# A change to a kernel

A Trainium2 kernel in Tile for eight cores. Each change is traced through the code before it is run; then its result is given, and at the end why.

## The inputs

From the reference program:

~~~python
kernel_name = 'mk_adaln_d1_jaxref_r8_0be8da'
~~~

The reference program's inputs, by name, type and shape, before any split over the cores:

~~~text
L0_attn_x: bfloat16 [8, 512, 128]
L0_attn_pre_norm_w: bfloat16 [128]
L0_attn_conv_w: bfloat16 [128, 1, 4]
L0_attn_conv_b: bfloat16 [128]
L0_attn_w_a: bfloat16 [128, 128]
L0_attn_w_i: bfloat16 [128, 128]
L0_attn_w_v: bfloat16 [128, 128]
L0_attn_out_proj_w: bfloat16 [128, 128]
L0_attn_decay_bias: bfloat16 [128]
L0_attn_ffn_norm_w: bfloat16 [128]
L0_attn_w_gate_up: bfloat16 [1024, 128]
L0_attn_w_down: bfloat16 [128, 512]
L0_ffn_gamma: bfloat16 [128]
L0_ffn_beta: bfloat16 [128]
L0_ffn_Wr: bfloat16 [128, 8]
L0_ffn_br: bfloat16 [8]
L0_ffn_W1: bfloat16 [8, 128, 512]
L0_ffn_b1: bfloat16 [8, 512]
L0_ffn_W2: bfloat16 [8, 512, 128]
L0_ffn_b2: bfloat16 [8, 128]
L0_c: bfloat16 [8, 128]
L0_wmod: bfloat16 [128, 768]
~~~

## The kernel

This version passes the check below.

~~~python
from contextlib import ExitStack
from concourse import mybir
from concourse.masks import make_identity
from concourse.replica_groups import PhysicalAddress, get_dma_mask_from_physical, logical_to_physical_core_id
F32 = mybir.dt.float32
BF = mybir.dt.bfloat16
ALU = mybir.AluOpType
ACT = mybir.ActivationFunctionType
AX = mybir.AxisListType
ET = mybir.EngineType
ALL = ("core_a", "core_b", "hbm")
LNEXP = "natural_log_exp_and_others"
def input_shard_spec():
    return {"L0_attn_x": (ALL, None, None), "L0_c": (ALL, None)}
def kernel(tc, ins, outs):
    nc = tc.nc
    pe, act, dve, pool, sp = nc.tensor, nc.scalar, nc.vector, nc.gpsimd, nc.sync
    out = outs[0]
    g = lambda k: ins[k][(slice(None),) * len(ins[k].shape)]
    with ExitStack() as es:
        sb = es.enter_context(tc.sbuf_pool(name="sb", bufs=1))
        ps = es.enter_context(tc.psum_pool(name="ps", bufs=1))
        def S(shape, dt, name):
            return sb.tile(shape, dt, name=name)
        def bank(tag, bufs, shape=(128, 512), dt=F32):
            return ps.tile(list(shape), dt, name=tag, tag=tag, bufs=bufs)
        W = lambda: bank("w", 4)
        TR = lambda: bank("tr", 1, (128, 512), BF)
        HV = lambda t_, h: t_[:, 256 * h:256 * h + 256]
        es.enter_context(tc.manual_schedule(engines={ET.PE, ET.Activation, ET.DVE, ET.Pool, ET.SP}))
        def load(t_, src):
            sp.dma_start(out=t_, in_=src)
        def col(k):
            t_ = S([128, 1], BF, "c_" + k)
            src = g(k)
            load(t_[:], src.rearrange("a d -> d a") if len(src.shape) == 2 else src.rearrange("(d a) -> d a", a=1))
            return t_
        x_sb = S([128, 2, 2, 128], BF, "x_sb")
        xv = g("L0_attn_x")[0].rearrange("(h p j) d -> p h j d", p=128, j=2)
        load(x_sb[:, 0], xv[:, 0])
        load(x_sb[:, 1], xv[:, 1])
        cT = col("L0_c")
        wmod = S([128, 768], BF, "wmod")
        load(wmod[:, 0:256], g("L0_wmod")[:, 0:256])
        wq = S([128, 3, 128], BF, "wq")
        for i, k in enumerate(["L0_attn_w_v", "L0_attn_w_a", "L0_attn_w_i"]):
            load(wq[:, i, :], g(k))
        load(wmod[:, 256:768], g("L0_wmod")[:, 256:768])
        cw = S([128, 4], BF, "cw")
        load(cw[:], g("L0_attn_conv_w").rearrange("d a k -> d (a k)"))
        pnw = col("L0_attn_pre_norm_w")
        cvb = col("L0_attn_conv_b")
        dcb = col("L0_attn_decay_bias")
        wo = S([128, 128], BF, "wo")
        load(wo[:], g("L0_attn_out_proj_w"))
        wgu = S([128, 2, 4, 128], BF, "wgu")
        load(wgu[:], g("L0_attn_w_gate_up").rearrange("(h p c) d -> p h c d", h=2, c=4))
        fnw = col("L0_attn_ffn_norm_w")
        wd = S([128, 128, 4], BF, "wd")
        load(wd[:], g("L0_attn_w_down").rearrange("d (p c) -> d p c", c=4))
        w1 = S([128, 8, 128, 4], BF, "w1")
        w2 = S([128, 8, 4, 128], BF, "w2")
        b1 = S([128, 8, 4], BF, "b1")
        def load_w2(lo, hi):
            load(w2[:, lo:hi], g("L0_ffn_W2")[lo:hi].rearrange("e (p c) h -> p e c h", c=4))
        def load_w1(lo, hi):
            load(w1[:, lo:hi], g("L0_ffn_W1")[lo:hi].rearrange("e d (p c) -> d e p c", c=4))
        load_w2(0, 2)
        load(b1[:], g("L0_ffn_b1").rearrange("e (p c) -> p e c", c=4))
        bet = col("L0_ffn_beta")
        load_w1(0, 4)
        load_w1(4, 8)
        load_w2(2, 4)
        load_w2(4, 8)
        gam = col("L0_ffn_gamma")
        wr = S([128, 8], BF, "wr")
        load(wr[:], g("L0_ffn_Wr"))
        b2 = S([8, 128], BF, "b2")
        load(b2[:], g("L0_ffn_b2"))
        br = S([128, 8], BF, "br")
        load(br[:], g("L0_ffn_br").rearrange("(a e) -> a e", a=1).to_broadcast([128, 8]))
        act.preload_act_table_set(LNEXP)
        om = S([128, 128], BF, "om")
        dve.memset(om[:], 1.0 / 128)
        junk = S([128, 512], BF, "junk")
        dve.memset(junk[:], 0.0)
        ident = S([128, 128], BF, "ident")
        make_identity(nc, ident[:])
        identf = S([128, 128], F32, "identf")
        pool.tensor_copy(identf[:], ident[:])
        eln = S([128, 1], F32, "eln")
        dve.memset(eln[:], 1e-5)
        erm = S([128, 1], F32, "erm")
        dve.memset(erm[:], 1e-6)
        hnT = S([128, 515], BF, "hnT")
        dve.memset(hnT[:, 0:3], 0.0)
        tmask = S([32, 4], F32, "tmask")
        ones1 = S([1, 128], BF, "ones1")
        dve.memset(ones1[:], 1.0)
        onesc = S([128, 256], F32, "onesc")
        pool.memset(onesc[:], 1.0)
        dve.reduce_sum(tmask[:], identf[0:32, 0:32].rearrange("p (t e) -> p t e", t=4), axis=AX.X)
        rb1 = S([128, 8, 4], BF, "rb1")
        pieces = [(0, 2), (2, 4)]
        every = [S([128, 8, 128 * (b - a)], BF, f"every{a}") for a, b in pieces]
        osb = lambda t: next(ev[:, 0, 128 * (t - a):128 * (t - a) + 128] for ev, (a, b) in zip(every, pieces) if a <= t < b)
        for ev in every:
            pool.memset(ev[:, 1:8], 0.0)
        def warm(n, cols=256):
            t_ = bank("jk", 1)
            for _ in range(n):
                pe.matmul(t_[:, 0:cols], om[:], junk[:, 0:cols], start=True, stop=True)
        warm(12)
        xs = lambda h, j: x_sb[:, h, j, :]
        mv = S([128, 2, 2, 2], F32, "mv")
        st = S([128, 2, 2, 6], F32, "st")
        lnv = S([128, 2, 2], F32, "lnv")
        rs = S([128, 2, 2], F32, "rs")
        z = S([128, 2, 2, 128], F32, "z")
        ce_ = S([128, 1], F32, "ce_")
        sc_ = S([128, 1], BF, "sc_")
        mod = S([128, 6], F32, "mod")
        sa, ca, ga, sb_, cb, gb = [mod[:, i:i + 1] for i in range(6)]
        def stats(h):
            for j in range(2):
                dve.bn_stats(st[:, h, j, :], xs(h, j))
            for j in range(2):
                dve.bn_aggr(mv[:, h, j, :], st[:, h, j, :])
        def rstd(h):
            act.activation(lnv[:, h], mv[:, h, :, 1], ACT.Ln, bias=eln[:])
            act.activation(rs[:, h], lnv[:, h], ACT.Exp, scale=-0.5)
        hT = S([128, 512], F32, "hT")
        hb = S([128, 512], BF, "hb")
        sq = S([128, 512], BF, "sq")
        lnr = S([128, 512], F32, "lnr")
        R = S([128, 512], F32, "R")
        tj = lambda ap: ap.rearrange("d (p j) -> d j p", j=2)
        zps = [None, None]
        def znorm(h, j):
            dve.tensor_scalar(z[:, h, j], xs(h, j), mv[:, h, j, 0:1], rs[:, h, j:j + 1], op0=ALU.subtract, op1=ALU.mult)
        def ztr(h):
            zps[h] = W()
            for j in range(2):
                pe.transpose(zps[h][:, j * 128:(j + 1) * 128], z[:, h, j], identf[:])
        def hmod(h):
            dve.tensor_scalar(tj(HV(hT, h)), zps[h][:, 0:256].rearrange("d (j p) -> d j p", j=2), ca, sa, op0=ALU.mult, op1=ALU.add)
        def rms(h, src, dst, eps, lnt, Rt):
            mp_ = W()
            pe.matmul(mp_[:, 0:256], om[:], HV(dst, h), start=True, stop=True)
            act.activation(HV(lnt, h), mp_[:, 0:256], ACT.Ln, bias=eps[:])
            act.activation(HV(Rt, h), HV(lnt, h), ACT.Exp, scale=-0.5)
        stats(0)
        stats(1)
        act.activation(lnv[:, 0], mv[:, 0, :, 1], ACT.Ln, bias=eln[:])
        act.activation(ce_[:], cT[:], ACT.Exp, scale=-1.0)
        act.activation(rs[:, 0], lnv[:, 0], ACT.Exp, scale=-0.5)
        rstd(1)
        dve.tensor_scalar(ce_[:], ce_[:], 1.0, None, op0=ALU.add)
        znorm(0, 0)
        dve.reciprocal(ce_[:], ce_[:])
        znorm(0, 1)
        dve.tensor_tensor(sc_[:], ce_[:], cT[:], op=ALU.mult)
        znorm(1, 0)
        znorm(1, 1)
        xT = S([128, 512], BF, "xT")
        xtp = ps.tile([128, 512], BF, name="xo", tag="xo", bufs=2)
        for h in range(2):
            for j in range(2):
                pe.transpose(xtp[:, 256 * h + 128 * j:256 * h + 128 * j + 128], xs(h, j), ident[:])
        mp = W()
        mpb = bank("xo", 2)
        def modcol(i, o):
            one = i in (1, 4)
            pe.matmul(o, wmod[:, 128 * i:128 * i + 128], sc_[:], start=True, stop=not one)
            if one:
                pe.matmul(o, ones1[:], ones1[:, 0:1], start=False, stop=True)
        ztr(0)
        for i in range(2):
            modcol(i, mp[:, i:i + 1])
        dve.tensor_copy(mod[:, 0:2], mp[:, 0:2])
        wqp = TR()
        for j in range(3):
            pe.transpose(wqp[:, j * 128:(j + 1) * 128], wq[:, j, :], ident[:])
        ztr(1)
        hmod(0)
        hmod(1)
        for i in range(2, 6):
            modcol(i, mpb[:, i:i + 1])
        warm(5)
        wqT = S([128, 3, 128], BF, "wqT")
        act.copy(xT[:].rearrange("d (h p j) -> d h j p", h=2, j=2), xtp[:].rearrange("d (h j p) -> d h j p", h=2, j=2))
        act.copy(wqT[:].rearrange("p a b -> p (a b)"), wqp[:, 0:384])
        act.activation(HV(sq, 0), HV(hT, 0), ACT.Square)
        act.activation(HV(sq, 1), HV(hT, 1), ACT.Square)
        mp_ = [W(), W()]
        for h in range(2):
            pe.matmul(mp_[h][:, 0:256], om[:], HV(sq, h), start=True, stop=True)
            warm(2)
        act.activation(HV(lnr, 0), mp_[0][:, 0:256], ACT.Ln, bias=erm[:])
        act.activation(HV(lnr, 1), mp_[1][:, 0:256], ACT.Ln, bias=erm[:])
        act.activation(HV(R, 0), HV(lnr, 0), ACT.Exp, scale=-0.5)
        act.activation(HV(R, 1), HV(lnr, 1), ACT.Exp, scale=-0.5)
        act.preload_act_table_set("sigmoid_and_others")
        scw = S([128, 4], F32, "scw")
        dve.tensor_tensor(scw[:], cw[:], pnw[:].to_broadcast([128, 4]), op=ALU.mult)
        wk = S([128, 4, 3, 128], BF, "wk")
        def taps(k):
            dve.tensor_scalar(wk[:, k].rearrange("p a b -> p (a b)"), wqT[:].rearrange("p a b -> p (a b)"), scw[:, k:k + 1], None, op0=ALU.mult)
        dve.tensor_copy(mod[:, 2:6], mpb[:, 2:6])
        for k in range(4):
            taps(k)
        woT = S([128, 3, 128], BF, "woT")
        wot0 = bank("tr", 1)
        pe.matmul(wot0[:, 0:128], wo[:], ident[:], start=True, stop=True)
        dve.tensor_copy(woT[:, 0], wot0[:, 0:128])
        bias = S([128, 3], F32, "bias")
        bp = W()
        for j in range(3):
            pe.matmul(bp[:, j:j + 1], wqT[:, j, :], cvb[:], start=True, stop=True)
        warm(3)
        for h in range(2):
            dve.tensor_tensor(hnT[:, 3 + 256 * h:259 + 256 * h], HV(hT, h), HV(R, h), op=ALU.mult)
        Cm = S([128, 128], BF, "Cm")
        pool.tensor_tensor(Cm[:], ident[:], om[:], op=ALU.subtract)
        for h in range(2):
            pool.tensor_copy(HV(hb, h), HV(hT, h))
        sgn = S([128, 2], F32, "sgn")
        m2 = mod[:, 2:6:3]
        pool.tensor_scalar(sgn[:], m2, 0.0, 2.0, op0=ALU.is_ge, op1=ALU.mult)
        pool.tensor_scalar(sgn[:], sgn[:], -1.0, None, op0=ALU.add)
        pool.tensor_tensor(m2, m2, sgn[:], op=ALU.mult)
        pool.tensor_scalar(m2, m2, 0.25, None, op0=ALU.max)
        pool.tensor_tensor(m2, m2, sgn[:], op=ALU.mult)
        gbc = S([128, 2, 128], BF, "gbc")
        gs = S([128, 2], F32, "gs")
        pool.tensor_copy(gs[:, 0:1], gb)
        pool.tensor_tensor(gs[:, 1:2], gb, sb_, op=ALU.mult)
        gc = S([128, 1], F32, "gc")
        pool.tensor_tensor(gc[:], gb, cb, op=ALU.mult)
        sbc = S([128, 1], BF, "sbc")
        pool.tensor_copy(sbc[:], sb_)
        fnwf = S([128, 1], F32, "fnwf")
        pool.tensor_copy(fnwf[:], fnw[:])
        gamf = S([128, 1], F32, "gamf")
        betB = S([128, 128], BF, "betB")
        b1f = S([128, 8, 4], F32, "b1f")
        dga = S([128, 128], BF, "dga")
        dgaC = S([128, 128], BF, "dgaC")
        dve.tensor_copy(bias[:], bp[:, 0:3])
        dve.tensor_tensor(bias[:, 1:2], bias[:, 1:2], dcb[:], op=ALU.add)
        dve.tensor_scalar(dga[:], ident[:], ga, None, op0=ALU.mult)
        dve.tensor_scalar(dgaC[:], Cm[:], ga, None, op0=ALU.mult)
        dve.tensor_copy(gbc[:], gs[:].unsqueeze(2).to_broadcast([128, 2, 128]))
        a = S([128, 512], F32, "a")
        ig = S([128, 512], F32, "ig")
        iv = S([128, 512], F32, "iv")
        a2 = S([128, 512], F32, "a2")
        def gate(h, j, q, c0=0):
            for k in range(4):
                pe.matmul(q[:, c0:c0 + 256], wk[:, k, j, :], hnT[:, k + 256 * h:k + 256 * h + 256], start=(k == 0), stop=(k == 3))
            return q
        qa0 = gate(0, 1, W())
        qa1 = gate(1, 1, W())
        qi0 = gate(0, 2, W())
        qi1 = gate(1, 2, W())
        gp = bank("xo", 2)
        pe.matmul(gp[:, 0:128], gbc[:, 0], ident[:], start=True, stop=True)
        pe.matmul(gp[:, 128:256], gbc[:, 1], ident[:], start=True, stop=True)
        pe.matmul(gp[:, 256:257], Cm[:], sbc[:], start=True, stop=True)
        wop = bank("xo", 2)
        qv = bank("tr", 1)
        for h in range(2):
            gate(h, 0, qv, 256 * h)
        pe.matmul(wop[:, 0:128], wo[:], dgaC[:], start=True, stop=True)
        pe.matmul(wop[:, 128:256], wo[:], dga[:], start=True, stop=True)
        gpa = S([128, 257], BF, "gpa")
        gbb, sgb = gpa[:, 0:128], gpa[:, 128:256]
        csb = S([128, 1], F32, "csb")
        act.activation(HV(a, 0), qa0[:, 0:256], ACT.Sigmoid, bias=bias[:, 1:2])
        act.activation(HV(a, 1), qa1[:, 0:256], ACT.Sigmoid, bias=bias[:, 1:2])
        act.activation(HV(ig, 0), qi0[:, 0:256], ACT.Sigmoid, bias=bias[:, 2:3])
        act.activation(HV(ig, 1), qi1[:, 0:256], ACT.Sigmoid, bias=bias[:, 2:3])
        act.copy(gpa[:], gp[:, 0:257])
        act.copy(csb[:], gp[:, 256:257])
        act.preload_act_table_set("sqrt_and_others")
        ac = S([128, 512], F32, "ac")
        cd = S([128, 512], F32, "cd")
        w = S([128, 512], F32, "w_")
        s_ = S([128, 512], F32, "s_")
        rec = S([128, 512], BF, "rec")
        def decay(h):
            for n in range(4):
                if h == 0 and n % 2 == 0:
                    dve.tensor_scalar(HV(ac, n // 2), HV(a, n // 2), 1e-10, None, op0=ALU.max)
                c0 = 256 * h + 64 * n
                dve.tensor_tensor_scan(cd[:, c0:c0 + 64], ac[:, c0:c0 + 64], onesc[:, 0:64], 1e10, op0=ALU.mult, op1=ALU.mult)
        decay(0)
        decay(1)
        for h in range(2):
            pool.tensor_tensor(HV(a2, h), HV(a, h), HV(a, h), op=ALU.mult)
        for h in range(2):
            dve.scalar_tensor_tensor(HV(iv, h), HV(qv, h), bias[:, 0:1], HV(ig, h), op0=ALU.add, op1=ALU.mult)
        wguT = S([128, 2, 4, 128], BF, "wguT")
        wdT = S([128, 4, 128], BF, "wdT")
        wdTc = S([128, 4, 128], BF, "wdTc")
        wgp = [ps.tile([128, 512], BF, name="w", tag="w", bufs=4), ps.tile([128, 512], BF, name="xo", tag="xo", bufs=2)]
        wdp = bank("tr", 1)
        for hf in range(2):
            for c in range(4):
                pe.transpose(wgp[hf][:, c * 128:(c + 1) * 128], wgu[:, hf, c, :], ident[:])
        warm(4)
        for c in range(4):
            pe.matmul(wdp[:, c * 128:(c + 1) * 128], wd[:, :, c], dgaC[:], start=True, stop=True)
        for h in range(2):
            act.activation(HV(w, h), HV(a2, h), ACT.Sqrt, scale=-1.0, bias=1.0)
        act.copy(woT[:, 1:3].rearrange("p a b -> p (a b)"), wop[:, 0:256])
        act.copy(wdTc[:].rearrange("p a b -> p (a b)"), wdp[:])
        for h in range(2):
            dve.scalar_tensor_tensor(HV(cd, h), HV(cd, h), 1.0, HV(iv, h), op0=ALU.min, op1=ALU.mult)
        for h in range(2):
            dve.scalar_tensor_tensor(HV(s_, h), HV(w, h), 1e-4, HV(cd, h), op0=ALU.max, op1=ALU.mult)
        dve.tensor_tensor_scan(HV(rec, 0), HV(ac, 0), HV(s_, 0), 0.0, op0=ALU.mult, op1=ALU.add)
        dve.tensor_tensor_scan(HV(rec, 1), HV(ac, 1), HV(s_, 1), rec[:, 255:256], op0=ALU.mult, op1=ALU.add)
        Mcb = S([128, 128], BF, "Mcb")
        w2g = S([128, 8, 4, 128], BF, "w2g")
        def scale_w2(es):
            for e in es:
                pool.tensor_tensor(w2g[:, e], w2[:, e], gbb.unsqueeze(1).to_broadcast([128, 4, 128]), op=ALU.mult)
        scale_w2(range(1))
        pool.tensor_copy(betB[:], bet[:].to_broadcast([128, 128]))
        pool.tensor_scalar(rb1[:], b1[:], 0.0, None, op0=ALU.max)
        scale_w2(range(1, 6))
        pool.tensor_copy(gamf[:], gam[:])
        sq2 = S([128, 512], BF, "sq2")
        hn2T = S([128, 512], BF, "hn2T")
        x1s, m2, xos = [], [], []
        def xo_pre(h):
            xo = bank("xo", 2)
            xos.append(xo)
            pe.matmul(xo[:, 0:256], dgaC[:], HV(hb, h), start=True, stop=False)
            pe.matmul(xo[:, 0:256], Cm[:], HV(xT, h), start=False, stop=False)
            pe.matmul(xo[:, 0:256], woT[:, 1], HV(rec, h), start=False, stop=False)
        tk = lambda ap, h, j: tj(HV(ap, h))[:, j, :]
        bs = [None]
        def bs_mm(h, lhs, rhs, stop=False):
            for j in range(2):
                t = 2 * h + j
                pe.matmul(bs[0][:, t * 128:(t + 1) * 128], lhs(j), rhs(j), start=False, stop=stop)
        for h in range(2):
            x1s.append(W())
            m2.append(W())
            pe.matmul(x1s[h][:, 0:256], ident[:], HV(hb, h), start=True, stop=False)
        b1ps = bank("jk", 1)
        b1v = b1ps[:, 0:32].rearrange("p (a b) -> p a b", a=8)
        pe.matmul(b1v, ident[:], b1[:], start=True, stop=False)
        def b1mm(es):
            for e in es:
                for c in range(4):
                    pe.matmul(b1v[:, e, c:c + 1], w1[:, e, :, c], bet[:], start=False, stop=False)
        b1mm(range(5))
        wdp2 = bank("tr", 1)
        for c in range(4):
            pe.matmul(wdp2[:, c * 128:(c + 1) * 128], wd[:, :, c], dga[:], start=True, stop=True)
        b1mm(range(5, 6))
        act.copy(wdT[:].rearrange("p a b -> p (a b)"), wdp2[:])
        pe.matmul(x1s[0][:, 0:256], woT[:, 0], HV(rec, 0), start=False, stop=True)
        ces = [(e, c) for e in range(8) for c in range(4)]
        cp = bank("tr", 1)
        def cemm(n):
            for _ in range(n):
                e, c = ces.pop(0)
                pe.matmul(cp[:, e:e + 1], w2g[:, e, c, :], rb1[:, e, c:c + 1], start=(c == 0), stop=(c == 3))
        rt = S([128, 4], F32, "rt")
        x1c = S([128, 512], F32, "x1c")
        def rms2_stats(h):
            for c in range(2):
                k = 256 * h + 128 * c
                pe.matmul(m2[h][:, c:c + 1], sq2[:, k:k + 128], om[:, 0:1], start=True, stop=True)
            act.copy(HV(x1c, h), x1s[h][:, 0:256])
            act.activation(rt[:, 2 * h:2 * h + 2], m2[h][:, 0:2], ACT.Sqrt, bias=erm[:])
        def rms2_rows(h):
            dve.reciprocal(rt[:, 2 * h:2 * h + 2], rt[:, 2 * h:2 * h + 2])
            for c in range(2):
                pe.matmul(m2[h][:, 256 + 128 * c:384 + 128 * c], rt[:, 2 * h + c:2 * h + c + 1].to_broadcast([128, 128]), identf[:], start=True, stop=True)
        def rms2_apply(h):
            dve.tensor_tensor(HV(hn2T, h), HV(x1c, h), m2[h][:, 256:512], op=ALU.mult)
        act.activation(HV(sq2, 0), x1s[0][:, 0:256], ACT.Square)
        b1mm(range(6, 8))
        pe.matmul(b1ps[:, 0:32], ones1[:], junk[0:1, 0:32], start=False, stop=True)
        rms2_stats(0)
        act.copy(b1f[:], b1v)
        pe.matmul(x1s[1][:, 0:256], woT[:, 0], HV(rec, 1), start=False, stop=True)
        act.activation(HV(sq2, 1), x1s[1][:, 0:256], ACT.Square)
        xo_pre(0)
        rms2_stats(1)
        act.preload_act_table_set("silu_and_others")
        def wgu_ev(h):
            dve.tensor_scalar(wguT[:, h].rearrange("p a b -> p (a b)"), wgp[h][:], fnwf[:], None, op0=ALU.mult)
        wgu_ev(0)
        rms2_rows(0)
        wgu_ev(1)
        rms2_rows(1)
        rms2_apply(0)
        rms2_apply(1)
        dgc = S([128, 128], BF, "dgc")
        dve.tensor_scalar(dgc[:], ident[:], gc[:], None, op0=ALU.mult)
        dve.tensor_scalar(Mcb[:], Cm[:], cb, None, op0=ALU.mult)
        av = S([128, 4, 512], BF, "av")
        xcb = S([128, 512], BF, "xcb")
        sq3 = S([128, 512], BF, "sq3")
        lnr3 = S([128, 512], F32, "lnr3")
        R3 = S([128, 512], F32, "R3")
        zb = S([128, 512], BF, "zb")
        sq4 = S([128, 512], BF, "sq4")
        lnr4 = S([128, 512], F32, "lnr4")
        R4 = S([128, 512], F32, "R4")
        xnT = S([128, 512], BF, "xnT")
        hc, hd, m3, m4 = xos, [None, None], [None, None], [None, None]
        def b2_m3(h):
            m3[h] = W()
            pe.matmul(m3[h][:, 0:256], om[:], HV(sq3, h), start=True, stop=True)
        def b2_exp3(h):
            act.activation(HV(lnr3, h), m3[h][:, 0:256], ACT.Ln, bias=eln[:])
            act.activation(HV(R3, h), HV(lnr3, h), ACT.Exp, scale=-0.5)
        def b2_z(h):
            dve.tensor_tensor(HV(zb, h), hc[h][:, 0:256], HV(R3, h), op=ALU.mult)
            hd[h] = W()
            pe.matmul(hd[h][:, 0:256], Mcb[:], HV(zb, h), start=True, stop=True)
        def b2_m4(h):
            m4[h] = W()
            pe.matmul(m4[h][:, 0:256], om[:], HV(sq4, h), start=True, stop=True)
        def b2_exp4(h):
            act.activation(HV(lnr4, h), m4[h][:, 0:256], ACT.Ln, bias=eln[:])
            act.activation(HV(R4, h), HV(lnr4, h), ACT.Exp, scale=-0.5)
        slp = S([128, 2, 256], F32, "slp")
        def glu(h, c):
            gp = W()
            pe.matmul(gp[:, 0:256], wguT[:, 0, c, :], HV(hn2T, h), start=True, stop=True)
            pe.matmul(gp[:, 256:512], wguT[:, 1, c, :], HV(hn2T, h), start=True, stop=True)
            if (h, c) == (0, 0):
                act.activation(slp[:, 0], gp[:, 0:256], ACT.Silu)
                return gp
            sl = sb.tile([128, 256], F32, name="sl", tag="sl", bufs=4)
            act.activation(sl[:], gp[:, 0:256], ACT.Silu)
            if (h, c) == (1, 3):
                for k in range(4):
                    pe.matmul(xos[0][:, 0:256], wdTc[:, k, :], HV(av[:, k], 0), start=False, stop=(k == 3))
                dve.tensor_copy(HV(xcb, 0), xos[0][:, 0:256])
                dve.tensor_tensor(HV(sq3, 0), HV(xcb, 0), HV(xcb, 0), op=ALU.mult)
                b2_m3(0)
            dve.tensor_tensor(HV(av[:, c], h), sl[:], gp[:, 256:512], op=ALU.mult)
        gp0 = glu(0, 0)
        glu(0, 1)
        act.copy(slp[:, 1], gp0[:, 256:512])
        pool.tensor_tensor(HV(av[:, 0], 0), slp[:, 0], slp[:, 1], op=ALU.mult)
        glu(0, 2)
        glu(0, 3)
        glu(1, 0)
        xo_pre(1)
        glu(1, 1)
        cemm(4)
        glu(1, 2)
        cemm(4)
        glu(1, 3)
        bs[0] = bank("jk", 1)
        pe.matmul(bs[0][:].rearrange("p (a b) -> p a b", a=4), om[:], sgb.unsqueeze(1).to_broadcast([128, 4, 128]), start=True, stop=False)
        for h in range(2):
            bs_mm(h, lambda j: ident[:], lambda j: xs(h, j))
        scale_w2(range(6, 8))
        act.preload_act_table_set(LNEXP)
        def bs_av(h, c0, c1):
            for c in range(c0, c1):
                bs_mm(h, lambda j: tk(av[:, c], h, j), lambda j: wdT[:, c, :])
        for c in range(4):
            pe.matmul(xos[1][:, 0:256], wdTc[:, c, :], HV(av[:, c], 1), start=False, stop=(c == 3))
        bs_av(0, 0, 4)
        dve.tensor_copy(HV(xcb, 1), hc[1][:, 0:256])
        dve.tensor_tensor(HV(sq3, 1), HV(xcb, 1), HV(xcb, 1), op=ALU.mult)
        b2_m3(1)
        pe.matmul(cp[:, 48:56], betB[:], wr[:], start=True, stop=True)
        for h in range(2):
            bs_mm(h, lambda j: tk(hb, h, j), lambda j: dga[:])
            bs_mm(h, lambda j: tk(rec, h, j), lambda j: woT[:, 2])
        brb = S([128, 8], F32, "brb")
        b2_exp3(0)
        b2_exp3(1)
        ce = S([128, 8], F32, "ce")
        cb2 = S([128, 8], F32, "cb2")
        tot = S([128, 1], F32, "tot")
        ddT = S([128, 4, 8], F32, "ddT")
        xcg = S([128, 256], F32, "xcg")
        xc1 = S([128, 256], BF, "xc1")
        b2_z(0)
        act.activation(HV(sq4, 0), hd[0][:, 0:256], ACT.Square, bias=csb[:])
        dve.tensor_tensor(brb[:], cp[:, 48:56], br[:], op=ALU.add)
        bs_av(1, 0, 4)
        b2_m4(0)
        b2_z(1)
        pe.matmul(cp[:, 8:16], b2[:], ident[0:8, 0:8], start=True, stop=True)
        cemm(16)
        dve.tensor_scalar(xcg[:], hd[0][:, 0:256], csb[:], gamf[:], op0=ALU.add, op1=ALU.mult)
        b2_exp4(0)
        dve.tensor_scalar(xc1[:], hd[1][:, 0:256], csb[:], None, op0=ALU.add)
        dve.tensor_tensor(HV(sq4, 1), xc1[:], xc1[:], op=ALU.mult)
        for h in range(2):
            bs_mm(h, lambda j: tk(zb, h, j), lambda j: dgc[:])
        cemm(8)
        b2_m4(1)
        dve.tensor_tensor(HV(xnT, 0), xcg[:], HV(R4, 0), op=ALU.mult)
        b2_exp4(1)
        acc = S([128, 4, 128], F32, "acc")
        dd = S([32, 128], BF, "dd")
        ddd = S([32, 4, 128], BF, "ddd")
        lg = S([128, 4, 8], F32, "lg")
        t8 = S([128, 4, 8], F32, "t8")
        G = S([128, 4, 8], F32, "G")
        mk = S([128, 4, 8], F32, "mk")
        sm = S([128, 4], F32, "sm")
        GT = S([32, 128], BF, "GT")
        bc = lambda ap: ap.to_broadcast([128, 4, 8])
        lp = cp[:, 64:96]
        def logits(h):
            for j in range(2):
                t = 2 * h + j
                pe.matmul(lp[:, t * 8:t * 8 + 8], tk(xnT, h, j), wr[:], start=True, stop=True)
        def router(k):
            if k == 0:
                dve.tensor_tensor(lg[:], lp.rearrange("p (a b) -> p a b", a=4), brb[:].unsqueeze(1).to_broadcast([128, 4, 8]), op=ALU.add)
                for t in range(4):
                    dve.max(t8[:, t], lg[:, t])
            elif k == 1:
                dve.tensor_tensor(mk[:], lg[:], bc(t8[:, :, 1:2]), op=ALU.is_ge)
                dve.tensor_tensor(lg[:], lg[:], bc(t8[:, :, 0:1]), op=ALU.subtract)
            elif k == 2:
                act.activation(G[:], lg[:], ACT.Exp)
            elif k == 3:
                dve.reduce_sum(sm[:], G[:], axis=AX.X)
                dve.reciprocal(sm[:], sm[:])
                dve.tensor_tensor(G[:], G[:], mk[:], op=ALU.mult)
                dve.tensor_tensor(G[:], G[:], bc(sm[:].unsqueeze(2)), op=ALU.mult)
        h1s = {}
        def cols(hs):
            return (0, 512) if len(hs) == 2 else (256 * hs[0], 256 * hs[0] + 256)
        def up_(e, hs, on_dve=(2,), cs=range(4)):
            lo, hi = cols(hs)
            h1 = h1s[e] if e in h1s else sb.tile([128, 4, 512], BF, name="h1", tag="h1", bufs=4)
            for c in cs:
                q = W()
                pe.matmul(q[:, 0:hi - lo], w1[:, e, :, c], xnT[:, lo:hi], start=True, stop=True)
                if c in on_dve:
                    dve.tensor_scalar(h1[:, c, lo:hi], q[:, 0:hi - lo], b1f[:, e, c:c + 1], 0.0, op0=ALU.add, op1=ALU.max)
                else:
                    act.activation(h1[:, c, lo:hi], q[:, 0:hi - lo], ACT.Relu, bias=b1f[:, e, c:c + 1])
            h1s[e] = h1
        ys = {}
        def dn(e, ts, tag=None):
            h1 = h1s[e]
            if tag:
                ys[e] = bank(tag, 2 if tag == "xo" else 1)
            y = ys[e]
            for t in ts:
                for c in range(4):
                    pe.matmul(y[:, t * 128:(t + 1) * 128], tk(h1[:, c], t // 2, t % 2), w2g[:, e, c, :],
                              start=(c == 0), stop=(c == 3))
        def gating(e, hs):
            y = ys[e]
            for h in hs:
                for j in range(2):
                    t = 2 * h + j
                    dve.scalar_tensor_tensor(osb(t) if e == 7 else acc[:, t], y[:, t * 128:(t + 1) * 128], G[:, t, e:e + 1],
                                             acc[:, t], op0=ALU.mult, op1=ALU.add)
        H0, H1, HB = (0,), (1,), (0, 1)
        def gtr():
            gtp = cp[0:32, 256:384]
            pe.transpose(gtp, G[:].rearrange("p t e -> p (t e)"), identf[:])
            act.copy(GT[:], gtp)
        A, B = (0, 1), (2, 3)
        dve.tensor_copy(ce[:], cp[:, 0:8])
        dve.scalar_tensor_tensor(cb2[:], cp[:, 8:16], gb, ce[:], op0=ALU.mult, op1=ALU.add)
        up_(0, H0, (0,), (0, 2, 3))
        dve.scalar_tensor_tensor(HV(xnT, 1), xc1[:], gamf[:], HV(R4, 1), op0=ALU.mult, op1=ALU.mult)
        up_(0, H0, (1,), (1,))
        for _ in range(6):
            pe.matmul(cp[:, 384:512], om[:], junk[:, 0:128], start=True, stop=True)
        logits(0)
        dve.reduce_sum(tot[:], cb2[:], axis=AX.X)
        dve.tensor_scalar(ddT[:], ce[:].unsqueeze(1).to_broadcast([128, 4, 8]), -1.0, tot[:], op0=ALU.mult, op1=ALU.add)
        def up(e, cs, on_dve=()):
            up_(e, HB, on_dve, cs)
        up_(0, H1, (1,))
        logits(1)
        router(0)
        up(1, (0,))
        dn(0, (0,), "xo")
        up(1, (1,), (1,))
        dn(0, (1,))
        up(1, (2, 3))
        router(1)
        pe.transpose(cp[0:32, 128:256], ddT[:].rearrange("p t e -> p (t e)"), identf[:])
        dn(0, (2,))
        router(2)
        act.copy(dd[:], cp[0:32, 128:256])
        pool.tensor_tensor(ddd[:], dd[:].unsqueeze(1).to_broadcast([32, 4, 128]), tmask[:].unsqueeze(2).to_broadcast([32, 4, 128]), op=ALU.mult)
        up(2, (0,))
        dn(0, (3,))
        router(3)
        up(2, (1,), (1,))
        dn(1, (0,), "xo")
        up(2, (2,))
        dn(1, (1,))
        gtr()
        up(2, (3,), (3,))
        up(3, (0,))
        pe.matmul(bs[0][:], GT[:], ddd[:].rearrange("p a b -> p (a b)"), start=False, stop=True)
        act.copy(acc[:].rearrange("p a b -> p (a b)"), bs[0][:])
        todo = [(0, H0), (0, H1)]
        u_ = [(e, c) for e in range(3, 8) for c in range(4)][1:]
        d_ = [(e, t) for e in range(1, 5) for t in range(4)][2:]
        d_ += [(e, t) for h in range(2) for e in range(5, 8) for t in (2 * h, 2 * h + 1)]
        tag = iter(("jk", "xo", "xo", "tr", "jk", "xo", "xo", "tr", "jk"))
        def down_step():
            e, t = d_.pop(0)
            new = t == 0 or (e > 4 and t == 2)
            dn(e, (t,), next(tag) if new else None)
            if t == 3:
                todo.extend([(e, H1)] if e > 4 else [(e, H0), (e, H1)])
            elif e > 4 and t == 1:
                todo.append((e, H0))
        def gate_step():
            if todo:
                e, h = todo.pop(0)
                gating(e, h)
        k = 0
        while u_:
            for step in "UUDUD":
                if step == "U" and u_:
                    e, c = u_.pop(0)
                    k += 1
                    up(e, (c,), (c,) if k % 4 == 1 else ())
                    gate_step()
                elif step == "D":
                    down_step()
        while d_:
            down_step()
            gate_step()
        while todo:
            gate_step()
        with tc.collective(replica_groups=[list(range(8))], shared_outs=[ev[:, 1:8] for ev in every], sems=len(pieces)) as cc:
            for arm in tc.SwitchCoreId([ET.Pool], n=128):
                rank = arm.logical % 8
                first = arm.logical - rank
                pa = [PhysicalAddress.from_phys(logical_to_physical_core_id(first + k)) for k in range(8)]
                mask = [get_dma_mask_from_physical(pa[k].phys, pa[0].phys) if k else 0 for k in range(8)]
                for sem, ev in zip(cc.sems, every):
                    if rank:
                        cc.remote_dma(ev[:, rank], ev[:, 0], remote_sem=sem, pid=pa[0].pnc, routing_id=pa[0].rid, dma_engine_mask=mask[rank])
                    else:
                        cc.wait_entry_barrier(synchronizes=[ev[:, 1:8]])
                        cc.wait_inc(sem, sum(m.bit_count() for m in mask), acquire=[ev[:, 1:8]])
        for (a, b), ev in zip(pieces, every):
            for r0, r1 in ((0, 1), (1, 8)):
                sp.dma_start(out=out[r0:r1].rearrange("b (h p j) d -> p b h (j d)", h=2, j=2)[:, :, a // 2], in_=ev[:, r0:r1, :])
~~~

## The check

Each version is built for the chip and then run in the instruction-level simulator with its race detector on. The run must end, and the outputs must be finite and agree with the reference within bounds. A version can fail by a data race, a semaphore race, a deadlock, NaN or inf, wrong values, a read of memory that it has not written, or a refusal by the build. The simulator fills memory that was never written with NaN and refuses most reads of bytes that still belong to an earlier tile. Tile gives a tile its slot at its first write; tiles of one tag take their slots in the order in which the code first writes them, while other ready work may be reordered; a deadlock over slots is found when the kernel is built.

## Change 1, to the kernel above

~~~diff
--- before.py
+++ after.py
@@ -432,6 +432,9 @@
         def b2_exp4(h):
             act.activation(HV(lnr4, h), m4[h][:, 0:256], ACT.Ln, bias=eln[:])
             act.activation(HV(R4, h), HV(lnr4, h), ACT.Exp, scale=-0.5)
+        def xo_down(h, cs):
+            for c in cs:
+                pe.matmul(xos[h][:, 0:256], wdTc[:, c, :], HV(av[:, c], h), start=False, stop=(c == 3))
         slp = S([128, 2, 256], F32, "slp")
         def glu(h, c):
             gp = W()
@@ -443,11 +446,9 @@
             sl = sb.tile([128, 256], F32, name="sl", tag="sl", bufs=4)
             act.activation(sl[:], gp[:, 0:256], ACT.Silu)
             if (h, c) == (1, 3):
-                for k in range(4):
-                    pe.matmul(xos[0][:, 0:256], wdTc[:, k, :], HV(av[:, k], 0), start=False, stop=(k == 3))
+                xo_down(0, range(4))
                 dve.tensor_copy(HV(xcb, 0), xos[0][:, 0:256])
                 dve.tensor_tensor(HV(sq3, 0), HV(xcb, 0), HV(xcb, 0), op=ALU.mult)
-                b2_m3(0)
             dve.tensor_tensor(HV(av[:, c], h), sl[:], gp[:, 256:512], op=ALU.mult)
         gp0 = glu(0, 0)
         glu(0, 1)
@@ -471,16 +472,14 @@
         def bs_av(h, c0, c1):
             for c in range(c0, c1):
                 bs_mm(h, lambda j: tk(av[:, c], h, j), lambda j: wdT[:, c, :])
-        for c in range(4):
-            pe.matmul(xos[1][:, 0:256], wdTc[:, c, :], HV(av[:, c], 1), start=False, stop=(c == 3))
+        xo_down(1, range(3))
+        b2_m3(0)
+        xo_down(1, (3,))
         bs_av(0, 0, 4)
         dve.tensor_copy(HV(xcb, 1), hc[1][:, 0:256])
         dve.tensor_tensor(HV(sq3, 1), HV(xcb, 1), HV(xcb, 1), op=ALU.mult)
         b2_m3(1)
         pe.matmul(cp[:, 48:56], betB[:], wr[:], start=True, stop=True)
-        for h in range(2):
-            bs_mm(h, lambda j: tk(hb, h, j), lambda j: dga[:])
-            bs_mm(h, lambda j: tk(rec, h, j), lambda j: woT[:, 2])
         brb = S([128, 8], F32, "brb")
         b2_exp3(0)
         b2_exp3(1)
@@ -493,11 +492,14 @@
         b2_z(0)
         act.activation(HV(sq4, 0), hd[0][:, 0:256], ACT.Square, bias=csb[:])
         dve.tensor_tensor(brb[:], cp[:, 48:56], br[:], op=ALU.add)
-        bs_av(1, 0, 4)
+        for h in range(2):
+            bs_mm(h, lambda j: tk(hb, h, j), lambda j: dga[:])
+            bs_mm(h, lambda j: tk(rec, h, j), lambda j: woT[:, 2])
         b2_m4(0)
         b2_z(1)
         pe.matmul(cp[:, 8:16], b2[:], ident[0:8, 0:8], start=True, stop=True)
-        cemm(16)
+        bs_av(1, 0, 4)
+        cemm(8)
         dve.tensor_scalar(xcg[:], hd[0][:, 0:256], csb[:], gamf[:], op0=ALU.add, op1=ALU.mult)
         b2_exp4(0)
         dve.tensor_scalar(xc1[:], hd[1][:, 0:256], csb[:], None, op0=ALU.add)
~~~

### Trace

1. The diff, hunk by hunk.
 - Hunk 1 adds `xo_down(h, cs)`: PE matmuls of `wdTc[:, c, :]` and `HV(av[:, c], h)` into `xos[h][:, 0:256]` (tag "xo").
 - Hunk 2, in `glu` at (1, 3): the loop over `k` becomes `xo_down(0, range(4))`, and `b2_m3(0)` (a tag "w" tile) is taken out.
 - Hunk 3: the `xos[1]` loop becomes `xo_down(1, range(3))`, `b2_m3(0)`, `xo_down(1, (3,))`. The eight `bs_mm` matmuls with `dga` and `woT[:, 2]` (bank `bs[0]`, tag "jk") are taken out.
 - Hunk 4: those eight come back where `bs_av(1, 0, 4)` stood. `bs_av(1, 0, 4)` moves behind the `b2` matmul, and `cemm(16)` becomes `cemm(8)` (bank `cp`, tag "tr").

2. `xo_down` names and operands. It is defined after `xos`, `wdTc` and `av`, and before its first call. With `cs = range(4)` it issues c = 0, 1, 2, 3 with `start=False` and `stop` at c = 3, the same four matmuls as the old loop over `k`. Its `c` is local, so does the `c` of `glu` survive for `HV(av[:, c], h)`? It does: a called function's loop variable does not touch the caller's, and `c` stays 3. Operands are bf16 SBUF [128, 128] and [128, 256], with a 256-column fp32 output inside one bank, which is legal for PE.

3. Producers for the two `xo_down` groups. For h = 0, `av[:, 0]` comes from pool through `slp`, and c = 1 to 3 from DVE during `glu(0, 1..3)`, all written earlier in the code. For h = 1, c = 3 reads the product that `glu(1, 3)` writes as its last line; PE waits on DVE there. Could PE, now holding `b2_m3(0)` before `xo_down(1, (3,))`, wait in a circle? `b2_m3(0)` needs `HV(sq3, 0)`, which DVE makes from `xos[0]` before the `av` product of (1, 3). DVE needs only `xo_down(0, ...)` and the two `gp` matmuls, all ahead on PE. No circle.

4. The split `xos[1]` group. Between its c = 2 and c = 3 matmuls lies `m3[0]`, a matmul with `start=True`. The Trainium skill's PSUM page says that such a start clears the written bits over its own 2 KiB bank only. `m3[0]` is a "w" tile and `xos[1]` an "xo" tile, both live, so the banks differ and the partial sum stands.

5. Slot order of "w" (four slots). First writes before the change: gp(1,0), gp(1,1), gp(1,2), gp(1,3), m3(0), m3(1), hd(0), m4(0), hd(1), m4(1). After it: `b2_m3(0)` still follows both matmuls of gp(1,3), and no other `W()` comes between, so the list is the same. m3(0) takes the slot of gp(1,0), whose last reader is the DVE product of `glu(1, 0)`, earlier on DVE. m4(0) takes gp(1,3)'s slot after the DVE product; hd(1) takes m3(0)'s after the Ln of `b2_exp3(0)`. None of these readers waits on a later PE instruction.

6. The `bs[0]` group. It opens with `om` and `sgb`, `start=True`, over all 512 columns; every `bs_mm` passes `start=False`, and the closing matmul is `GT` with `ddd`, `stop=True`. The moved blocks are the sixteen matmuls of `bs_av(1, 0, 4)` split as 4 values of c by 2 of j = 8, and the eight of `dga`/`woT[:, 2]`. Each is still issued exactly once. Step 1's eight is 2 halves times 2 calls times 2 j, which agrees; `bs_av(1, 0, 4)` is 8, not 16, by its own product. Order within the sum changes only rounding. `hb`, `rec` and `woT[:, 2]` are written long before, so moving their reads later is harmless. The lambdas run inside the same trip that makes them, so late binding of `c` and `h` does no harm.

7. PE placement in hunk 4. The order is now `b2_z(0)`, eight `bs_mm`, `b2_m4(0)`, `b2_z(1)`, `b2`, `bs_av(1, 0, 4)`, `cemm(8)`. `b2_m4(0)` needs `sq4` from ACT, which needs hd(0) and `csb`; `b2_z(1)` needs R3(1), made by `b2_exp3(1)` from m3(1). All producers lie ahead, so there is no deadlock here.

8. The `cemm` count. `ces` holds 8 × 4 = 32 pairs (e, c), and `cemm(n)` pops n from the front. Calls in the new code: `cemm(4)` after `glu(1, 1)` does e = 0; `cemm(4)` after `glu(1, 2)` does e = 1; the changed `cemm(8)` does e = 2 and 3; the untouched `cemm(8)` after the `dgc` block does e = 4 and 5. The sum is 4 + 4 + 8 + 8 = 24. Before the change it was 4 + 4 + 16 + 8 = 32, which emptied the list. Does any other call take up the last eight? No further `cemm` is printed after the one before `b2_m4(1)`, and the diff adds none.

9. Who else could write `cp[:, 6:8]`? The other writes to `cp` are columns 48:56 (`betB`), 8:16 (`b2`), 64:96 (`lp`), 384:512 (junk), 128:256 (`ddT`) and 256:384 (`gtp`). None covers columns 6 and 7. The write that did was `pe.matmul(cp[:, e:e + 1], ...)` for e = 6 and 7, now never issued.

10. Who reads them? `dve.tensor_copy(ce[:], cp[:, 0:8])` reads all eight columns on all 128 partitions, unconditionally. `cp` sits in the single "tr" slot, last held by `wdp2`, which wrote columns 0 to 511. Columns 6 and 7 therefore still carry bytes of `wdp2`, never written as `cp`. Could a `start=True` matmul elsewhere in the bank count as writing them? The PSUM page says the clear touches bits, not data, so it does not. The simulator refuses a DVE copy's read of an earlier tile's bytes.

11. Weighing. The regrouping of `xo_down`, m3(0) and the `bs[0]` blocks holds. The missing eight `cemm` matmuls are certain on every schedule, and their first effect is the `ce` copy, before `cb2`, `tot`, `ddT` and the outputs. If the read were let through, stale values would reach `ce` and the output would be wrong, but the refusal is met sooner. The forecast is a read, in `cp[:, 6:8]`, of bytes still belonging to another tile.

Verdict before the run: it reads memory that it has not written, or goes out of bounds (chance of passing: 3 in 100).

### Result

The version read memory that it had not written, or went out of bounds.

~~~text
concourse.bass_interp.WorkerFailure: Worker process crashed during simulation: 1 (exit code 1), 2 (exit code 1), 3 (exit code 1), 4 (exit code 1), 5 (exit code 1), 6 (exit code 1), 7 (exit code 1), 8 (exit code 1)
Worker 1 raised RuntimeError: Attempt to read data for psum tensor tr_485 (id: 33) accessed memory that's potentially conflicting with
- tr_474 (line 26, id: 32)
(The other workers' errors are in this exception's `raised`, and on stderr.)
~~~

## Trying a fix

Steps 8 to 10 found this fault. The refused read is of psum tensor `tr_485`, `cp`, over bytes of `tr_474`, by the steps' account `wdp2`. The repair must supply the eight missing `cemm` matmuls before the `ce` copy; restoring the count in the changed call does so.

~~~diff
--- before.py
+++ after.py
@@ -500,5 +500,5 @@
         pe.matmul(cp[:, 8:16], b2[:], ident[0:8, 0:8], start=True, stop=True)
         bs_av(1, 0, 4)
-        cemm(8)
+        cemm(16)
         dve.tensor_scalar(xcg[:], hd[0][:, 0:256], csb[:], gamf[:], op0=ALU.add, op1=ALU.mult)
         b2_exp4(0)
~~~

With 4 + 4 + 16 + 8 = 32 pops, `ces` is emptied and columns 0 to 7 of `cp` are all written before `dve.tensor_copy(ce[:], cp[:, 0:8])`. The added matmuls read `w2g` of experts 4 to 7 at the places where the passing kernel reads them, after `scale_w2(range(6, 8))`, so no new wait arises. The remaining risk is a second fault in the moved `bs_mm` or `m3(0)` blocks, which the trace found sound. Chance of passing: 95 in 100.

The patched version passed the check.

The run confirms that the read of `cp` is now met by written bytes, and it showed no second fault; the patched version was not run on a chip. The eight added matmuls are two experts' worth, not those of experts 4 to 7: the changed call now takes experts 4 and 5 as well, and the later `cemm(8)` takes 6 and 7, the two that were missing. The patch cures the fault and adds no ordering of its own. It gives up the change's smaller `cemm` block before `b2_m4(1)`. Making the later `cemm(8)` a `cemm(16)` would supply the eight matmuls too; the moved blocks passed only together.

## Why change 1 failed

The deciding rule comes from the check's text: most reads of bytes that still belong to an earlier tile are refused, the `ce` copy's among them. Before the change the four `cemm` calls emptied `ces`, so all eight columns that the `ce` copy reads had been written.

A chip would be harmed (not run): `ce` would take products of `wd` and `dga` for two experts, and `tot` sums over all eight columns of `cb2`, so `ddT` is wrong throughout.

The trace in hindsight. The forecast was right. Step 8 decided it, and steps 9 and 10 carried its count to the read.

One false count stands in step 6: "the sixteen matmuls of `bs_av(1, 0, 4)`". Four values of c by two of j give 8, as the same step then says itself; nothing rests on the slip.

The patched version keeps the split `xos[1]` group, the moved `b2_m3(0)` and the reordered `bs[0]` matmuls, so under the simulator those pass together, as steps 3 to 7 expected. That says nothing about a chip.

To carry over. When a change alters the argument of a helper that pops a shared worklist, add up all its calls against the list's length, then check whether a later read covers the entries left over.
